# A change to a kernel

A Trainium2 kernel in raw Bass. Each change is traced through the code before it is run; then its result is given, and at the end why.

## The inputs

The reference program's inputs, by name, type and shape:

~~~text
L0_attn_x: float32 [4, 1024, 128]
L0_attn_ln_gamma: float32 [128]
L0_attn_ln_beta: float32 [128]
L0_attn_w_qkv: float32 [128, 384]
L0_attn_b_qkv: float32 [384]
L0_attn_w_out: float32 [128, 128]
L0_attn_b_out: float32 [128]
L0_ffn_Wg_s: float32 [256, 128]
L0_ffn_Wu_s: float32 [256, 128]
L0_ffn_Wd_s: float32 [128, 256]
L0_ffn_Wg: float32 [8, 256, 128]
L0_ffn_Wu: float32 [8, 256, 128]
L0_ffn_Wd: float32 [8, 128, 256]
L0_ffn_Wr: float32 [8, 128]
L0_ffn_rb: float32 [8]
L1_attn_Wq: float32 [2048, 128]
L1_attn_Wk: float32 [2048, 128]
L1_attn_Wv: float32 [2048, 128]
L1_attn_Wo: float32 [128, 2048]
L1_attn_lambda_q1: float32 [8, 128]
L1_attn_lambda_k1: float32 [8, 128]
L1_attn_lambda_q2: float32 [8, 128]
L1_attn_lambda_k2: float32 [8, 128]
L1_attn_rms_scale: float32 [256]
L1_ffn_w_gate: float32 [352, 128]
L1_ffn_w_up: float32 [352, 128]
L1_ffn_w_down: float32 [128, 352]
~~~

## The kernel

This version passes the check below. Parts that the changes do not touch are left out, as marked.

~~~python
import math
from collections import Counter
from contextlib import ExitStack
import concourse.bass as bass
from concourse import mybir
ALU = mybir.AluOpType
ACT = mybir.ActivationFunctionType
AX = mybir.AxisListType.X
F32 = mybir.dt.float32
F32R = mybir.dt.float32r
I32 = mybir.dt.int32
B, T, C = 4, 1024, 128
# ... lines 13 to 22 left out
NTAU = B * 64
# ... lines 24 to 32 left out
    def wait_ge(self, name, value):
        if value > self.seen.get(name, 0):
            self.seen[name] = value
            self.e.wait_ge(self.sems[name], value)
# ... lines 37 to 44 left out
        self.steps, self.clock, self.due, self.bank = [], 0, {}, {}
        self.user, self.before = {}, {}
# ... lines 47 to 49 left out
        self.bank[step] = banks[0]
        self.before[step] = list(dict.fromkeys(self.user[k] for k in banks if k in self.user))
# ... lines 52 to 59 left out
class Tally:
    def __init__(self, plan, signals, read):
# ... lines 62 to 64 left out
        for place, step in enumerate(plan.steps):
# ... lines 66 to 72 left out
    def at(self, name, *step, i=None):
        return name, self.value[name, step] - (0 if i is None else self.by[name, step] - i)
    def now(self, name, *step):
        rises, first, end = self.rises.get(name, []), 0, len(self.rises.get(name, []))
        while first < end:
            mid = (first + end) // 2
            first, end = (mid + 1, end) if rises[mid][0] < self.place[step] else (first, mid)
        return name, rises[first - 1][1] if first else 0
    def freed(self, *step):
        return [self.at(*t) for before in self.plan.before[step] for t in self.read[before[0]](*before[1:])]
RINGED = {"turn_h", "project", "values", "row2", "divide", "turn_o", "out_project", "m_turn_x", "route", "spread",
          "finish", "small2", "fold", "c_turn_x", "c_project", "turn_weights", "turn_down", "d_turn_x", "gate", "up",
          "d_turn_h", "d_down"}
RINGED_ACT = {"turn_h", "project", "row2", "turn_o"}
FOLLOWS = {
# ... lines 88 to 93 left out
    "d_turn_x": lambda j: [(1, ("d_turn_low", j))],
# ... lines 95 to 106 left out
SIGNALS = {
    "one": {"a_z": 1},
    "first": {"a_first_dve": 45, "a_first_pool": 4, "a_first_act": 6, "a_wh": 1, "a_ws": 1},
# ... lines 110 to 145 left out
    "scale": {"c_wsc": 2},
    "fold": {"c_wm_pe": 1, "c_wma": 3, "c_wm": 2, "c_wv": 1},
    "c_turn_x": {"c_xT_pe": 1, "c_xT": 2},
    "c_turn_low": {"c_xTl": 1},
    "keep_x": lambda b, part: {"c_xk": 2, "c_xTl": 2} if part is None else {"c_xk": 1, "c_xTl": 1},
    "c_project": {"c_T_pe": 1, "c_T": 2},
    "c_project_low": {"c_Tl": 1},
    "score": {"c_S": 1, "c_nm": 1},
    "exponent": {"c_ex": 1},
    "combine": lambda n: {"c_cc": 2, "c_D": 2, "c_Dd": 2 if n == NTAU - 1 else 0},
    "turn": {"c_tr": 1, "c_dh": 1},
    "low": {"c_dl": 1},
    "pv": lambda p, part: {"c_pv": 1, "c_yh": 1, "c_yl": 1} if part == 3 else {},
    "output": {"c_og": 1, "c_sq": 1, "c_yg": 1},
    "factor": {"c_f": 2, "c_fp": 1},
    "weigh": {"c_wg": 2},
    "add": lambda u, k: {"c_add": 1} if u < 8 * B - 1 else {"c_last": 2},
    "load_weights": {"d_w": 112},
    "wq": lambda k, i: ON_POOL(i),
    "turn_weights": {"d_wt": 1, "d_wth": 2},
# ... lines 166 to 174 stand in the diff
    "up": {"d_gu": 1, "d_h": 1},
    "hq": lambda j, i: (ON_DVE if j == NJ - 2 else ON_POOL)(i),
    "d_turn_h": {"d_h_pe": 1, "d_hT": 2},
    "d_down": {"d_dn": 1, "d_add": 1, "d_out": 16},
    "l_norm": {"d_ln": 8, "d_lnp": 2},
    "lxq": lambda i, k: (ON_POOL if i else ON_DVE)(k),
    "l_turn_x": {"d_x_pe": 1, "d_xh": 1, "d_xl": 1},
    "l_gate": {"d_gu": 1, "d_sg": 1},
    "l_up": {"d_gu": 1},
# ... lines 184 to 188 left out
READ = {
# ... lines 190 to 206 left out
    "fold": lambda h: [("c_wm", "fold", h)],
    "c_turn_x": lambda *a: [("c_xT", "c_turn_x", *a)],
    "c_project": lambda v: [("c_T", "c_project", v)],
    "score": lambda *a: [("c_ex", "exponent", *a)],
    "turn": lambda *a: [("c_dl", "low", *a)],
    "output": lambda n: [("c_yg", "output", n)],
# ... lines 213 to 219 stand in the diff
    "d_down": lambda j: [("d_add", "d_down", j)],
    "l_turn_x": lambda i: [("d_xl", "l_turn_x", i)],
    "l_gate": lambda i: [("d_g", "l_silu", i)],
    "l_up": lambda i: [("d_h", "l_times", i)],
    "l_down": lambda i: [("d_add", "l_down", i)],
}
def plan_all():
# ... lines 227 to 246 left out
    p.do("first")
# ... lines 248 to 259 left out
    for u in range(NU):
        b, gr = divmod(u, 4)
        s0 = 8 * u
        if gr == 1 and b + 1 < B:
            for i, f in enumerate(norm("x", b + 1) + norm("xn", b + 1)):
# ... lines 265 to 289 left out
    for at, step in zip((2, 3, 4, 5, 8, 9, 15, 16, 17, 18, 24, 26, 30, 32, 36, 46), prepare(0)):
# ... lines 291 to 293 left out
    for s in range(8 * NU + LAG0 + 2):
        for i in range(8):
            um, m = divmod(2 * s + i // 4, 16)
            ue, m_e = divmod(2 * (s - LAG0) + i // 4, 16)
            up, m_p = divmod(2 * (s - LAG0 - 1) + i // 4, 16)
            if um < NU:
                t, half = (m % 4, m // 4) if um == 0 and m < 8 else (m // 2, m % 2)
                on_ring("maxima", um, t, i % 4, half)
            if 0 <= ue < NU:
                p.on([act_ring.take()], "scores", ue, m_e, (i + 2) % 4)
            if i % 4 == 1 and 0 <= up < NU:
                if m_p == 0:
                    p.on([4], "sums", up, m_p)
                else:
                    p.do("sums", up, m_p)
# ... lines 309 to 332 left out
    at = [30, 33, 44, 66, 69, 80, 102, 105]
# ... lines 334 to 388 left out
        at = {NJ - 3: (0, 1, 1.5, 6, 8, 10, 12, 14, 14.5, 18, 19, 20),
              NJ - 2: (0, 1, 1.5, 5, 6, 6.5, 7, 7.5)}.get(j, (0, 1, 1.5, 6, 8, 10, 12, 14, 14.5, 19, 20, 32))
# ... lines 391 to 453 left out
def memory(nc, io):
# ... lines 455 to 460 left out
    def sb(name, shape, dt=F32):
        nonlocal top
        t = put(name, shape, dt, top)
        top += (4 * math.prod(shape[1:]) + 31) // 32 * 32
        return t
    def plain(t):
        name, shape, offset = where[t.name]
        return nc.alloc_sbuf_tensor_at(name + "_f", shape, F32, offset=offset)
# ... lines 469 to 498 left out
    m.hTh = [sb(f"a_hTh{i}", [128, T], F32R) for i in range(2)]
    assert top >= A_EARLY + 16384, top
    m.Ks[0] = sb("a_Ks0", [128, T], F32R)
    m.Qs[0] = sb("a_Qs0", [128, T], F32R)
# ... lines 503 to 506 left out
    m.OT = sb("a_OT", [128, T])
    m.Oa = sb("a_Oa", [128, NT, 128])
    m.Oc = sb("a_Oc", [128, T])
# ... lines 510 to 518 left out
    m.nb = sb("a_nb", [128, NT])
# ... lines 520 to 522 left out
    for i in range(2):
        m.xh[i] = sb(f"b_xh{i}", [128, T], F32R)
        m.xl[i] = sb(f"b_xl{i}", [128, T], F32R)
# ... lines 526 to 545 left out
    m.rr = sb("c_rr", [128, 4, 2])
# ... lines 547 to 560 left out
    m.X = [[sb(f"c_{n}0", [128, T], F32R) for n in ("xth", "xtl")]]
    m.xkh, m.xkl = [sb("c_" + n, [128, T], F32R) for n in ("xkh", "xkl")]
    assert top <= A_EARLY + 16384
    top = free_from
    m.P1 = [[sb(f"c_P0_{i}", [128, T]) for i in range(4)], [sb("c_P1_0", [128, T])]]
    m.X.append([sb(f"c_{n}1", [128, T], F32R) for n in ("xth", "xtl")])
    m.P1[1] += [sb(f"c_P1_{i}", [128, T]) for i in range(1, 4)]
# ... lines 568 to 578 left out
    m.tf = [plain(t[1]) for t in m.t1]
    m.xf = [plain(x[1]) for x in m.X]
    top = gap1
    m.fwh = sb("d_wh", [128, 2, NF], F32R)
    m.fwl = sb("d_wl", [128, 2, NF], F32R)
    m.fwd = sb("d_wd", [128, 3, 128])
    m.fx = sb("d_x", [128, 2, 128])
    m.fxh = sb("d_xh", [128, 2, 128], F32R)
    m.fxl = sb("d_xl", [128, 2, 128], F32R)
    m.fst = sb("d_st", [128, 2, 6])
# ... lines 589 to 596 stand in the diff
    m.tc = sb("d_tc", [128, 2 * NF])
# ... lines 598 to 604 stand in the diff
            v.at("b_hf", "product", NITEM - 1), v.at("b_hl", "halves", NITEM - 1), ("b_sc", v.end["b_sc"]),
            ("b_r", v.end["b_r"]), ("b_cw_act", v.end["b_cw_act"]), ("b_cwd", v.end["b_cwd"])]
def a_early_free(v):
    return [v.at("a_st", "scores", 14, 15, 1), v.at("a_qk_pe", "project", 15, 0, 1),
            v.at("a_v_dve", "values", 3, 1), v.at("a_xn", "residual", 3), v.at("a_hT_pe", "turn_h", 3, 1)]
def a_free(v, *step):
    return [v.at("a_oe", "sums", NU - 1, 7), v.at("a_oe", "sums", NU - 1, 15), v.at("a_st", "scores", NU - 1, 15, 1),
            v.now("a_add", *step), v.now("a_rc", *step)]
def scalar_engine(e, w, v, m):
    at, P = v.at, m.P8
    def bank(*step):
        return P[:, v.plan.bank[step], :]
    def normed(dst, src, t):
        e.activation(dst[:, t, :], src[:, t, :], ACT.Identity, bias=m.nb[:, t:t + 1],
                     scale=m.rs[:, t:t + 1]).then_inc(m.S["a_first_act"])
    def first():
# ... lines 621 to 631 left out
        e.activation(m.wqkh[:, :, :, :], m.wqk[:, :, :, :], ACT.Copy).then_inc(m.S["a_wh"])
# ... lines 633 to 637 left out
        ps = bank("turn_h", b, c)
# ... lines 639 to 659 left out
    def row2(u, c):
        ps, t = bank("row2", u, c), m.mT[u % 2][c]
# ... lines 662 to 664 left out
        e.activation(t[:, 0, :], ps[0:16, 0:128], ACT.Copy).then_inc(m.S["a_mt_act"])
        e.activation(t[:, 1, :].bitcast(F32), ps[0:16, 0:128], ACT.Copy).then_inc(m.S["a_mt_act"])
# ... lines 667 to 671 left out
    def sums(u, hs):
        c, kt = divmod(hs, 8)
        if kt == 7:
# ... lines 675 to 677 left out
            e.activation(m.OT[:, 512 * c:512 * c + 512], P[:, 4, :], ACT.Copy).then_inc(m.S["a_oe"])
    def turn_o(b, r):
# ... lines 680 to 682 left out
        e.activation(m.Oc[:, 512 * r:512 * r + 512], bank("turn_o", b, r), ACT.Copy).then_inc(m.S["a_oc_act"])
    def m_turn_x(b, c):
# ... lines 685 to 690 left out
        e.activation(m.xh[b % 2][:, 512 * c:512 * c + 512], bank("m_turn_x", b, c), ACT.Copy).then_inc(m.S["b_xh"])
# ... lines 692 to 694 left out
    def spread(b):
# ... lines 696 to 698 left out
        e.activation(m.cwT[:, :], bank("spread", b)[0:64, 0:128], ACT.Copy).then_inc(m.S["b_cw_act"])
# ... lines 700 to 706 left out
    def halves(n):
# ... lines 708 to 710 left out
        e.activation(m.hh[n % 4][:, :], m.hf[n % 3][:, :], ACT.Copy).then_inc(m.S["b_hh"])
    def down(n):
        q, k = divmod(n, 2 * NE)
        if k == 2 * NE - 1:
# ... lines 715 to 717 left out
            e.activation(m.yT[:, :], P[:, 6, :], ACT.Copy).then_inc(m.S["b_y"])
# ... lines 719 to 721 left out
    def small2():
        w.wait_ge(*at("c_lam_pe", "small2"))
        e.activation(m.nlam[:, :], bank("small2")[:, 0:8], ACT.Copy, scale=-1.0).then_inc(m.S["c_lmn"])
    def fold(h):
        ps, a = bank("fold", h), m.cstg[h % 2]
# ... lines 727 to 729 left out
        e.activation(m.mhi[:, h, :], ps[:, 0:256], ACT.Copy, scale=float(128.0 ** -0.5)).then_inc(m.S["c_wma"])
        e.activation(m.gh[:, h, 256:384], ps[:, 256:384], ACT.Copy).then_inc(m.S["c_wma"])
        w.wait_ge(*at(f"c_stg{h % 2}", "c_load", h))
        e.activation(m.gh[:, h, 0:256], a[:, 8:10, :].rearrange("p a b -> p (a b)"),
                     ACT.Copy).then_inc(m.S["c_wma"])
    def c_turn_x(b, c):
        ps, cs = bank("c_turn_x", b, c), slice(512 * c, 512 * c + 512)
# ... lines 737 to 744 left out
        e.activation(m.X[b % 2][0][:, cs], ps, ACT.Copy).then_inc(m.S["c_xT"])
        e.activation(m.xf[b % 2][:, cs], ps, ACT.Copy).then_inc(m.S["c_xT"])
    def keep_x(b, part):
# ... lines 748 to 753 left out
        for c in range(2) if part is None else [part]:
            cs = slice(512 * c, 512 * c + 512)
            e.activation(m.xkh[:, cs], xv[:, cs], ACT.Copy).then_inc(m.S["c_xk"])
    def c_project(n):
        ps = bank("c_project", n)
        hi, full = [t[:, :, :].rearrange("p s q -> p (s q)") for t in (m.t1[n % 2][0], m.tf[n % 2])]
# ... lines 760 to 765 left out
        e.activation(hi, ps, ACT.Copy).then_inc(m.S["c_T"])
        e.activation(full, ps, ACT.Copy).then_inc(m.S["c_T"])
    def exponent(n, s):
# ... lines 769 to 771 left out
        if n > 3:
            w.wait_ge(*at("c_tr", "turn", n - 4, 1))
            w.wait_ge(*at("c_D", "combine", n - 4))
# ... lines 775 to 777 left out
        e.activation(m.P1[s][n % 4][:, :], P[:, k:k + 2, :].rearrange("p c k -> p (c k)"), ACT.Exp,
                     bias=m.nm[:, n % 4, s:s + 1],
                     accum_out=m.sm[u % 2][:, s, t:t + 1]).then_inc(m.S["c_ex"])
    def turn(n, half):
        p, o = n // 2, 128 * (n % 2)
        w.wait_ge(*at("c_tr", "turn", n, half))
# ... lines 784 to 787 left out
        e.activation(m.DT[p % 2][0][:, 4 * half:4 * half + 4, o:o + 128],
                     bank("turn", n, half).rearrange("p (t q) -> p t q", t=4), ACT.Copy).then_inc(m.S["c_dh"])
    def pv(p, part):
        if part == 3:
# ... lines 792 to 794 left out
            e.activation(m.Yh[p % 2][:, :], P[:, 6, 0:256], ACT.Copy).then_inc(m.S["c_yh"])
    def output(n):
        u, t = divmod(n, 8)
        ps = bank("output", n)
# ... lines 799 to 806 left out
        e.activation(m.YG[u % 2][:, t, :], ps[:, 256:384], ACT.Copy).then_inc(m.S["c_yg"])
    def weigh(u, k):
        w.wait_ge(*at("c_fp", "factor", u, 0, 8))
        for t in (2 * k, 2 * k + 1):
            w.wait_ge(*at("c_yg", "output", 8 * u + t))
            e.activation(m.YG[u % 2][:, t, :], m.YG[u % 2][:, t, :], ACT.Copy,
                         scale=m.ff[u % 2][:, 2, t:t + 1]).then_inc(m.S["c_wg"])
    def turn_weights(t):
        r = min(128, NF - 128 * t)
        src = bank("turn_weights", t)[:, 0:2 * r].rearrange("p (j r) -> p j r", j=2)
# ... lines 817 to 819 left out
        e.activation(m.fwh[:, :, 128 * t:128 * t + r], src, ACT.Copy).then_inc(m.S["d_wth"])
        e.activation(m.fwf[:, :, 128 * t:128 * t + r], src, ACT.Copy).then_inc(m.S["d_wth"])
    def rows(ps, dst):
        e.activation(dst[:, 0:2, :].rearrange("p j q -> p (j q)"), ps[:, 0:256], ACT.Copy).then_inc(m.S["d_hT"])
        e.activation(dst[0:96, 2, :], ps[0:96, 256:384], ACT.Copy).then_inc(m.S["d_hT"])
# ... lines 825 to 827 left out
    def norm2(j):
        w.wait_ge(*at("d_ln", "norm2", j))
        if j:
            w.wait_ge(*at("d_x_pe", "d_turn_x", j - 1))
        for i in range(2):
            e.activation(m.fx[:, i, :], m.xres[:, 2 * j + i, :], ACT.Identity, bias=m.fnb[:, i:i + 1],
# ... lines 834 to 845 stand in the diff
        w.wait_ge(*at("d_gu", "gate", j, i))
        if j:
            w.wait_ge(*at("d_h_pe", "d_turn_h", j - 1, 1))
        else:
            w.wait_ge(*at("d_h_pe", "turn_down"))
        tanh(bank("gate", j, i), i)
# ... lines 852 to 856 left out
    def l_turn_x(i):
        w.wait_ge(*at("d_x_pe", "l_turn_x", i))
        w.wait_ge(*at("d_gu", "up", NJ - 2, 1))
        e.activation(m.fxh[:, i, :], bank("l_turn_x", i)[:, 0:128], ACT.Copy).then_inc(m.S["d_xh"])
    def l_gate(i):
        w.wait_ge(*at("d_gu", "l_gate", i))
        w.wait_ge(*at("d_h_pe", "d_turn_h", NJ - 2, 1))
        tanh(bank("l_gate", i), i)
    parts = dict(first=first, first_hn=first_hn, turn_h=turn_h, project=project, row2=row2, scores=scores, sums=sums,
# ... lines 866 to 868 left out
                 norm2=norm2, turn_weights=turn_weights,
                 turn_down=turn_down, d_turn_x=d_turn_x, gate=gate, d_turn_h=d_turn_h, l_turn_x=l_turn_x,
# ... lines 871 to 880 left out
def norm_apply(e, w, v, m, who, b, k):
    at = v.at
    src, dst = norm_tiles(m, who, b)
# ... lines 884 to 905 left out
    for t in (2 * k, 2 * k + 1):
        e.tensor_scalar(dst[:, t, :], src[:, t, :], m.mv[:, t, 0:1], m.rs[:, t:t + 1], ALU.subtract,
                        ALU.mult).then_inc(m.S["ln_apply"])
def on_vector(who, b):
    return who == "x1" or (who == "x2" and b == 0)
def quant_tiles(m, kind, j):
    if kind == "wq":
        r = min(128, NF - 128 * j) if j < 3 else 128
        src = m.xn[0:r, 2 * j:2 * j + 2, :].rearrange("p j d -> p (j d)") if j < 3 else m.h[:, 0, :]
        i, first, nb = 0, 0, 16 if j < 3 else 22
    elif kind == "xq":
        r, src, i, first, nb = 128, m.fx[:, :, :].rearrange("p i d -> p (i d)"), 0, 0, 16
    elif kind == "hq":
        r, src, i, first, nb = 128, m.h[:, :, :].rearrange("p i d -> p (i d)"), 1, 0, 44
    elif kind == "lxq":
# ... lines 921 to 927 stand in the diff
def quant_snap(e, w, v, m, kind, j, i):
    _, _, _, tn, tc, _, _ = quant_tiles(m, kind, j)
    sem = "d_qd" if quant_on_vector(kind, j) else "d_qp"
    w.wait_ge(*v.at("d_q", kind, j, 5))
    if i == 7:
        w.wait_ge(*v.at(sem, kind, j, 6))
    e.tensor_tensor(tn, tn, tc, ALU.add if i == 6 else ALU.subtract).then_inc(m.S[sem])
def vector_engine(e, w, v, m):
    at, P = v.at, m.P8
    before_norm = norm_places(v)
    def bank(*step):
        return P[:, v.plan.bank[step], :]
    def first_stats(src, h, done):
        for t in range(4 * h, 4 * h + 4):
            e.bn_stats(m.st[:, t, :], src[:, t, :]).then_inc(m.S["a_first_dve"])
# ... lines 943 to 948 left out
    def first_apply(src, dst, h, power):
        c = slice(4 * h, 4 * h + 4)
        w.wait_ge("a_first_pool", power)
        e.scalar_tensor_tensor(out=m.nb[:, c], in0=m.mv[:, c, 0], scalar=-1.0, in1=m.rs[:, c], op0=ALU.mult,
                               op1=ALU.mult).then_inc(m.S["a_first_dve"])
        for t in (4 * h, 4 * h + 2):
            e.tensor_scalar(dst[:, t, :], src[:, t, :], m.mv[:, t, 0:1], m.rs[:, t:t + 1], ALU.subtract,
                            ALU.mult).then_inc(m.S["a_first_dve"])
    def first():
# ... lines 958 to 972 left out
        e.tensor_tensor(m.wqkl[:, :, :, :], m.wqk[:, :, :, :], m.wqkh[:, :, :, :].bitcast(F32),
                        ALU.subtract).then_inc(m.S["a_ws"])
    def first_hn():
        first_apply(m.xn, m.hn, 1, 4)
    def ln_stats(who, b, k):
        src, _ = norm_tiles(m, who, b)
# ... lines 979 to 986 left out
        for t in (2 * k, 2 * k + 1):
            e.bn_stats(m.st[:, t, :], src[:, t, :]).then_inc(m.S["ln"])
# ... lines 989 to 1007 left out
    def turn_h(b, c):
        cs = slice(512 * c, 512 * c + 512)
        if b == 0:
            w.wait_ge(*at("a_hT_act", "turn_h", b, c))
            e.tensor_tensor(m.hTl[0][:, cs], m.hT[:, cs], m.hTh[0][:, cs].bitcast(F32),
                            ALU.subtract).then_inc(m.S["a_first_dve"])
    def values(b, r):
        dst = m.Vp[b % 2][:, 0:NT * 144].rearrange("p (t h d) -> p t h d", t=NT, d=9)[:, 4 * r:4 * r + 4, :, 0:8]
        src = bank("values", b, r).rearrange("p (t h d) -> p t h d", t=4, d=8)
# ... lines 1017 to 1021 left out
        for i in range(4):
            e.tensor_tensor(dst[:, i], src[:, i], bv, ALU.add).then_inc(m.S["a_v_dve"])
    def project(u, wh, c):
# ... lines 1025 to 1028 left out
        e.tensor_scalar(m.th[q][:, :].bitcast(F32R), m.tq[q][:, :], 1.0, 0.0, ALU.mult, ALU.add).then_inc(s)
        w.wait_ge(*at("a_first_dve", "project", u, wh, c, i=1))
        e.tensor_scalar(m.th[q][:, :], m.th[q][:, :], m.msk[:, wh:wh + 1], 0.0, ALU.mult, ALU.add).then_inc(s)
# ... lines 1032 to 1034 left out
    def maxima(u, t, j, half):
        w.wait_ge(*at("a_max_pe", "maxima", u, t, j, half))
# ... lines 1037 to 1046 left out
    def divide(u, r):
# ... lines 1048 to 1054 left out
        e.tensor_tensor(m.Oa[:, 4 * r:4 * r + 4, 32 * gr:32 * gr + 32].rearrange("p t (j d) -> p t j d", j=4),
                        vw[:, :, :, 0:8], m.rc[r][:, :, :].unsqueeze(3).to_broadcast([128, 4, 4, 8]),
                        ALU.mult).then_inc(m.S["a_on"])
# ... lines 1058 to 1062 left out
    def m_turn_x(b, c):
# ... lines 1064 to 1067 left out
        e.tensor_tensor(m.xl[b % 2][:, cs], bank("m_turn_x", b, c), m.xh[b % 2][:, cs].bitcast(F32),
                        ALU.subtract).then_inc(m.S["b_xl"])
# ... lines 1070 to 1073 left out
    def choose_step(b, k):
# ... lines 1075 to 1087 left out
        elif k in (4, 10):
            one = R[2] if k == 4 else R[4]
            e.tensor_tensor(one, one, W8, ALU.mult).then_inc(s)
# ... lines 1091 to 1094 left out
        elif k == 7:
            e.scalar_tensor_tensor(out=R[3], in0=R[2], scalar=-2.0, in1=R[1], op0=ALU.mult, op1=ALU.add).then_inc(s)
        elif k == 13:
            e.tensor_tensor(R[2], R[2], R[4], ALU.add).then_inc(s)
        else:
            if b:
                w.wait_ge(*at("b_cw_pe", "spread", b - 1))
            e.tensor_tensor(R[5], R[2], R[1], ALU.mult).then_inc(s)
    def product(n):
# ... lines 1104 to 1113 left out
        e.tensor_tensor(m.hf[n % 3][:, :], m.sg[n % 3][:, :], P[:, v.plan.bank["item", n] + 1, :],
                        ALU.mult).then_inc(m.S["b_hf"])
    def halves(n):
# ... lines 1117 to 1119 left out
        e.tensor_tensor(m.hl[n % 4][:, :], m.hf[n % 3][:, :], m.hh[n % 4][:, :].bitcast(F32),
                        ALU.subtract).then_inc(m.S["b_hl"])
# ... lines 1122 to 1126 left out
    def small():
        vw, s = m.lam[:, :, :].rearrange("p (a b) d -> p a b d", b=2), m.S["c_lam"]
        w.wait_ge("c_w0", 32)
        e.tensor_tensor(vw[:, :, 0], vw[:, :, 0], vw[:, :, 1], ALU.mult).then_inc(s)
# ... lines 1131 to 1134 left out
    def small_exp():
        w.wait_ge(*at("c_lam_act", "small_exp"))
        e.scalar_tensor_tensor(out=m.ld[:, :], in0=m.le[:, 0:1], scalar=LI, in1=m.le[:, 1:2], op0=ALU.add,
                               op1=ALU.subtract).then_inc(m.S["c_lam"])
        w.wait_ge(*at("c_lam", "small_exp", i=1))
        e.tensor_scalar(m.dg[:, :], m.ident_t[0:8, 0:8], m.ld[:, 0:1], None, ALU.mult).then_inc(m.S["c_lam"])
    def scale(h):
        w.wait_ge(*at(f"c_stg{h % 2}", "c_load", h))
        w.wait_ge("c_w0", 32)
        for j in range(2):
            e.tensor_scalar(m.cstg[h % 2][:, 6 + j, :], m.cstg[h % 2][:, 6 + j, :], m.rsc[:, j:j + 1], 1.0 - LI,
                            ALU.mult, ALU.mult).then_inc(m.S["c_wsc"])
    def fold(h):
        ps, a = bank("fold", h), m.cstg[h % 2]
# ... lines 1149 to 1151 left out
        e.scalar_tensor_tensor(out=m.mlo[:, h, :], in0=ps[:, 0:256], scalar=float(128.0 ** -0.5),
                               in1=m.mhi[:, h, :].bitcast(F32), op0=ALU.mult, op1=ALU.subtract).then_inc(m.S["c_wm"])
        e.tensor_tensor(m.gl[:, h, 256:384], ps[:, 256:384], m.gh[:, h, 256:384].bitcast(F32),
                        ALU.subtract).then_inc(m.S["c_wm"])
        w.wait_ge(*at("c_wma", "fold", h, i=3))
        e.tensor_tensor(m.gl[:, h, 0:256], a[:, 8:10, :].rearrange("p a b -> p (a b)"),
                        m.gh[:, h, 0:256].bitcast(F32), ALU.subtract).then_inc(m.S["c_wv"])
    def c_turn_low(b, c):
        cs = slice(512 * c, 512 * c + 512)
        w.wait_ge(*at("c_xT", "c_turn_x", b, c))
        e.tensor_tensor(m.X[b % 2][1][:, cs], m.xf[b % 2][:, cs], m.X[b % 2][0][:, cs].bitcast(F32),
                        ALU.subtract).then_inc(m.S["c_xTl"])
    def keep_x(b, part):
        xv = m.xn[:, :, :].rearrange("p t d -> p (t d)")
        for k, c in enumerate(range(2) if part is None else [part]):
            cs = slice(512 * c, 512 * c + 512)
            w.wait_ge(*at("c_xk", "keep_x", b, part, i=k + 1))
            e.tensor_tensor(m.xkl[:, cs], xv[:, cs], m.xkh[:, cs].bitcast(F32),
                            ALU.subtract).then_inc(m.S["c_xTl"])
# ... lines 1171 to 1177 left out
    def combine(n):
# ... lines 1179 to 1181 left out
        e.reciprocal(m.rr[:, n % 4, 0:1], m.sm[u % 2][:, 1, t:t + 1]).then_inc(m.S["c_cc"])
        w.wait_ge(*at("c_cc", "combine", n, i=1))
        if n > 3:
            w.wait_ge(*at("c_D", "combine", n - 4))
        w.wait_ge(*at("c_lmn", "small2"))
        e.tensor_scalar(m.rr[:, n % 4, 1:2], m.sm[u % 2][:, 0, t:t + 1], m.nlam[:, h:h + 1], m.rr[:, n % 4, 0:1],
                        ALU.mult, ALU.mult).then_inc(m.S["c_cc"])
        if n == NTAU - 1:
            p0, p1 = [m.P1[s][n % 4][:, 0:T // 2] for s in range(2)]
            w.wait_ge(*at("c_cc", "combine", n))
            e.tensor_scalar(p1, p1, m.rr[:, n % 4, 1:2], 0.0, ALU.mult, ALU.add).then_inc(m.S["c_Dd"])
            w.wait_ge(*at("c_Dd", "combine", n, i=1))
            e.tensor_tensor(p0, p0, p1, ALU.add).then_inc(m.S["c_Dd"])
    def low(n, half):
        p, o = n // 2, 128 * (n % 2)
        hi, lo = [m.DT[p % 2][l][:, 4 * half:4 * half + 4, o:o + 128] for l in range(2)]
        w.wait_ge(*at("c_dh", "turn", n, half))
        e.tensor_tensor(lo, bank("turn", n, half).rearrange("p (t q) -> p t q", t=4), hi.bitcast(F32),
                        ALU.subtract).then_inc(m.S["c_dl"])
    def pv(p, part):
        if part == 3:
# ... lines 1203 to 1205 left out
            e.tensor_tensor(m.Yl[p % 2][:, :], P[:, 6, 0:256], m.Yh[p % 2][:, :].bitcast(F32),
                            ALU.subtract).then_inc(m.S["c_yl"])
    def factor(u, first, end):
        r = slice(first, end)
# ... lines 1210 to 1213 left out
        e.scalar_tensor_tensor(out=F[:, 0, r], in0=s1, scalar=1e-5, in1=s1, op0=ALU.mult,
                               op1=ALU.mult).then_inc(m.S["c_f"])
        w.wait_ge(*at("c_f", "factor", u, first, end, i=1))
        e.scalar_tensor_tensor(out=F[:, 1, r], in0=q[:, r], scalar=1.0 / 256, in1=F[:, 0, r], op0=ALU.mult,
                               op1=ALU.add).then_inc(m.S["c_f"])
    def add(u, k):
# ... lines 1220 to 1222 left out
        for t in (2 * k, 2 * k + 1):
# ... lines 1224 to 1229 left out
            e.scalar_tensor_tensor(out=xs, in0=m.YG[u % 2][:, t, :], scalar=m.ff[u % 2][:, 2, t:t + 1], in1=xs,
                                   op0=ALU.mult, op1=ALU.add).then_inc(m.S["c_last"])
    def quant(kind, j, i):
        src, mx, sc, tn, tc, r, nb = quant_tiles(m, kind, j)
# ... lines 1234 to 1236 left out
        def wide(ap):
            return ap.unsqueeze(2).to_broadcast([r, nb, 16])
        if i == 0:
# ... lines 1240 to 1244 left out
            elif kind == "xq":
                w.wait_ge(*at("d_xn", "norm2", j))
            elif kind == "hq":
                w.wait_ge(*at("d_h", "up", j, 1))
            elif kind == "lxq":
                w.wait_ge(*at("d_ln", "l_norm", i=7 + j))
            else:
                w.wait_ge(*at("d_h", "l_times", j))
            e.tensor_reduce(mx, blk(src), AX, ALU.max, apply_absolute_value=True).then_inc(s)
# ... lines 1254 to 1259 left out
        if i == 1:
            e.tensor_scalar(sc, mx, 1.0 / 6.0, 1e-12, ALU.mult, ALU.max).then_inc(s)
        elif i == 2:
            e.reciprocal(mx, sc).then_inc(s)
        elif i == 3:
            e.scalar_tensor_tensor(out=blk(tn), in0=blk(src), scalar=1.0 - 2.0 ** -23, in1=wide(mx), op0=ALU.mult,
                                   op1=ALU.mult).then_inc(s)
        elif i == 4:
            e.tensor_scalar(tc.bitcast(I32), tn.bitcast(I32), 0x7F800000, None, ALU.bitwise_and).then_inc(s)
        elif i == 5:
            e.tensor_scalar(tc, tc, 1.0, 1.5 * 2.0 ** 22, ALU.max, ALU.mult).then_inc(s)
        else:
# ... lines 1272 to 1274 left out
            e.tensor_tensor(blk(src), blk(tn), wide(sc), ALU.mult).then_inc(s)
    def turn_weights_low(t):
        r = min(128, NF - 128 * t)
        hi, lo, full = [a[:, :, 128 * t:128 * t + r] for a in (m.fwh, m.fwl, m.fwf)]
        w.wait_ge(*at("d_wth", "turn_weights", t))
        e.tensor_tensor(lo, full, hi.bitcast(F32), ALU.subtract).then_inc(m.S["d_wtl"])
    def norm1(j):
        s = m.S["d_ln"]
        for i in range(2):
            w.wait_ge(*at("c_add", "add", 2 * j + 1, 3))
            e.bn_stats(m.fst[:, i, :], m.xres[:, 2 * j + i, :]).then_inc(s)
        for i in range(2):
            w.wait_ge(*at("d_ln", "norm1", j, i=2 + i))
            e.bn_aggr(m.fmv[:, i, :], m.fst[:, i, :]).then_inc(s)
        w.wait_ge(*at("d_ln", "norm1", j, i=4))
        e.tensor_scalar(m.fvr[:, 0, :], m.fmv[:, :, 1], 1e-5, None, ALU.add).then_inc(s)
    def norm2(j):
# ... lines 1292 to 1303 stand in the diff
    def times_up(ps, i):
        e.scalar_tensor_tensor(out=m.h[:, i, :], in0=m.h[:, i, :], scalar=0.5, in1=ps[:, 0:NF], op0=ALU.mult,
                               op1=ALU.mult).then_inc(m.S["d_h"])
    def gate_factor(j, i):
        w.wait_ge(*at("d_sg", "gate", j, i))
        double_silu(bank("gate", j, i), i)
    def up(j, i):
        w.wait_ge(*at("d_g", "gate_factor", j, i))
        w.wait_ge(*at("d_gu", "up", j, i))
        times_up(bank("up", j, i), i)
# ... lines 1314 to 1318 left out
    def l_norm():
        j, s, two = NJ - 1, m.S["d_ln"], range(2)
# ... lines 1321 to 1323 left out
        for i in two:
            w.wait_ge(*at("d_ln", "l_norm", i=1 + i))
            w.wait_ge(*at("d_xn", "norm2", j - 1))
            e.bn_aggr(m.fmv[:, i, :], m.fst[:, i, :]).then_inc(s)
        for i in two:
            w.wait_ge(*at("d_ln", "l_norm", i=3 + i))
            e.tensor_scalar(m.fvr[:, 0, i:i + 1], m.fmv[:, i, 1:2], 1e-5, None, ALU.add).then_inc(s)
        for i in two:
            w.wait_ge(*at("d_lnp", "l_norm", i=1 + i))
            w.wait_ge(*at("d_x_pe", "d_turn_x", j - 1))
            e.tensor_scalar(m.fx[:, i, :], m.xres[:, 2 * j + i, :], m.fmv[:, i, 0:1], m.fvr[:, 1, i:i + 1],
                            ALU.subtract, ALU.mult).then_inc(s)
    def l_turn_x(i):
        w.wait_ge(*at("d_xh", "l_turn_x", i))
        e.tensor_tensor(m.fxl[:, i, :], bank("l_turn_x", i)[:, 0:128], m.fxh[:, i, :].bitcast(F32),
                        ALU.subtract).then_inc(m.S["d_xl"])
# ... lines 1340 to 1342 left out
    def l_times(i):
        w.wait_ge(*at("d_g", "l_silu", i))
        w.wait_ge(*at("d_gu", "l_up", i))
# ... lines 1346 to 1350 left out
    parts = dict(first=first, first_hn=first_hn, ln_stats=ln_stats, ln_gather=ln_gather, ln_apply=ln_apply,
# ... lines 1352 to 1355 left out
                 combine=combine, low=low, pv=pv, factor=factor, add=add, turn_weights_low=turn_weights_low,
                 norm1=norm1, norm2=norm2, d_turn_low=d_turn_low, gate_factor=gate_factor, up=up, d_down=d_down,
# ... lines 1358 to 1364 left out
def tensor_engine(e, w, v, m):
    at, P, ident = v.at, m.P8, m.ident
    def bank(*step):
        for t in v.freed(*step):
            w.wait_ge(*t)
        return P[:, v.plan.bank[step], :]
    def turn_h(b, c):
        ps = bank("turn_h", b, c)
# ... lines 1373 to 1381 left out
        ps = bank("values", b, r)
# ... lines 1383 to 1388 left out
    def project(u, wh, c):
        b, gr = divmod(u, 4)
        ps = bank("project", u, wh, c)
        cs = slice(512 * c, 512 * c + 512)
        w.wait_ge(*at("a_ws", "first"))
        w.wait_ge(*at("a_hh" if b else "a_first_dve", "turn_h", b, c))
        for i, (a, h) in enumerate(((m.wqkh, m.hTh), (m.wqkh, m.hTl), (m.wqkl, m.hTh))):
            tt = e.matmul(ps, a[:, wh, gr, :], h[b % 2][:, cs], start=(i == 0), stop=(i == 2))
        tt.then_inc(m.S["a_qk_pe"])
    def maxima(u, t, j, half):
        ps, r = bank("maxima", u, t, j, half), slice(32 * j, 32 * j + 32)
        if u == 0:
            w.wait_ge(*at("a_first_dve", "project", 0, 1, half))
        else:
            w.wait_ge(*at("a_qs", "project", u, 1, half))
# ... lines 1404 to 1407 left out
        ps = bank("row2", u, c)
# ... lines 1409 to 1412 left out
        ps, r = bank("scores", u, hs, j), slice(32 * j, 32 * j + 32)
# ... lines 1414 to 1432 left out
        ps = bank("divide", u, r)
# ... lines 1434 to 1438 left out
        ps = bank("turn_o", b, r)
# ... lines 1440 to 1444 left out
        ps = bank("out_project", b, r)
# ... lines 1446 to 1452 left out
        ps = bank("m_turn_x", b, c)
# ... lines 1454 to 1457 left out
    def route(b, c):
        ps = bank("route", b, c)
        w.wait_ge(*at("b_xl", "m_turn_x", b, c))
        w.wait_ge(*at("b_wsplit", "small_weights"))
        for i in range(4):
            cs = slice(512 * c + 128 * i, 512 * c + 128 * i + 128)
            for n, (x, wr) in enumerate(((m.xh, m.wrh), (m.xl, m.wrh), (m.xh, m.wrl))):
# ... lines 1465 to 1467 left out
        ps = bank("spread", b)
        w.wait_ge(*at("b_r", "choose_step", b, 14))
        e.transpose(ps[0:64, 0:128], m.rt[5][:, :, :].rearrange("p t x -> p (t x)"), ident).then_inc(m.S["b_cw_pe"])
    def item(n):
# ... lines 1472 to 1475 left out
        first = v.plan.bank["item", n]
        w.wait_ge(*at("b_xl", "m_turn_x", b, c))
        w.wait_ge(*at("b_wsplit", "split", x))
        for half, ps, s in ((0, P[:, first, :], "b_gate"), (256, P[:, first + 1, :], "b_up")):
            col = half + 128 * i
            for j, (a, h) in enumerate(((m.wh, m.xh), (m.wl, m.xh), (m.wh, m.xl))):
                tt = e.matmul(ps, a[:, x, col:col + 128], h[b % 2][:, cs], start=(j == 0), stop=(j == 2))
            tt.then_inc(m.S[s])
    def down(n):
# ... lines 1485 to 1490 left out
        for j, (a, h) in enumerate(((m.wh, m.hh), (m.wl, m.hh), (m.wh, m.hl))):
# ... lines 1492 to 1495 left out
        ps = bank("finish", q)
# ... lines 1497 to 1501 left out
        ps = bank("small2")
# ... lines 1503 to 1505 left out
        ps, a = bank("fold", h), m.cstg[h % 2]
# ... lines 1507 to 1514 left out
        ps = bank("c_turn_x", b, c)
# ... lines 1516 to 1519 left out
    def c_project(n):
        b, p, h = n // 32, n // 8 % 4, n % 8
        xth, xtl = m.X[b % 2]
        ps = bank("c_project", n)
# ... lines 1524 to 1526 left out
        for s in range(2):
            for i, (a, x) in enumerate(((m.mhi, xth), (m.mlo, xth), (m.mhi, xtl))):
# ... lines 1529 to 1531 left out
    def score(n, s):
# ... lines 1533 to 1537 left out
        ps = P[:, k:k + 2, :]
# ... lines 1539 to 1542 left out
        for i, (a, x) in enumerate(((Th, xth), (Th, xtl), (Tl, xth))):
            for c in range(2):
                tt = e.matmul(ps[:, c, :], a[:, s, qs], x[:, 512 * c:512 * c + 512], start=(i == 0), stop=(i == 2))
        tt.then_inc(m.S["c_S"])
    def turn(n, half):
        ps = bank("turn", n, half)
        if n == NTAU - 1:
            w.wait_ge(*at("c_D" if half else "c_Dd", "combine", n))
        else:
            w.wait_ge(*at("c_D", "combine", n))
        for i in range(4):
            kt = 4 * half + i
            tt = e.transpose(ps[:, 128 * i:128 * i + 128], m.P1[0][n % 4][:, 128 * kt:128 * kt + 128], ident)
        tt.then_inc(m.S["c_tr"])
    def pv(p, part):
        b, half = p // 32, part // 2
        w.wait_ge(*at("c_dl", "low", 2 * p + 1, half))
        w.wait_ge(*at("c_dl", "low", 2 * p, 1))
        if b:
            w.wait_ge(*at("c_xTl", "keep_x", b, half))
        else:
            w.wait_ge(*at("c_xTl", "keep_x", 0, None, i=1 + half))
        if part == 0:
            bank("pv", p, 0)
        for i in range(2):
            kt = 2 * part + i
            for j, (x, l) in enumerate(((m.xkh, 0), (m.xkl, 0), (m.xkh, 1))):
# ... lines 1570 to 1573 left out
    def output(n):
        h, p, qs = n // 2 % 8, n // 2, slice(128 * (n % 2), 128 * (n % 2) + 128)
        w.wait_ge(*at("c_yl", "pv", p, 3))
        ps = bank("output", n)
        for j, (y, g) in enumerate(((m.Yh, m.gh), (m.Yh, m.gl), (m.Yl, m.gh))):
# ... lines 1579 to 1582 left out
        ps = bank("turn_weights", t)
# ... lines 1584 to 1593 left out
        ps = bank("turn_down")
        w.wait_ge(*at("d_q", "wq", 3, 8))
        turn_rows(ps, 0)
    def d_turn_x(j):
        ps = bank("d_turn_x", j)
# ... lines 1599 to 1601 left out
        tt.then_inc(m.S["d_x_pe"])
    def product(ps, i, k):
        w.wait_ge(*at("d_wtl", "turn_weights_low", 2))
        for n, (a, g) in enumerate(((m.fxh, m.fwh), (m.fxh, m.fwl), (m.fxl, m.fwh))):
            tt = e.matmul(ps[:, 0:NF], a[:, i, :], g[:, k, :], start=(n == 0), stop=(n == 2))
        tt.then_inc(m.S["d_gu"])
    def gate(j, i):
        ps = bank("gate", j, i)
        w.wait_ge(*at("d_xl", "d_turn_low", j))
        product(ps, i, 0)
    def up(j, i):
        product(bank("up", j, i), i, 1)
    def d_turn_h(j, i):
        ps = bank("d_turn_h", j, i)
# ... lines 1616 to 1626 left out
        ps = bank("d_down", j)
# ... lines 1628 to 1632 left out
    def l_turn_x(i):
        ps = bank("l_turn_x", i)
        w.wait_ge(*at("d_q", "lxq", i, 8))
        e.transpose(ps[:, 0:128], m.fx[:, i, :], ident).then_inc(m.S["d_x_pe"])
    def l_gate(i):
        ps = bank("l_gate", i)
        w.wait_ge(*at("d_xl", "l_turn_x", i))
# ... lines 1640 to 1643 left out
        ps = bank("l_down", i)
# ... lines 1645 to 1656 left out
def gpsimd_engine(e, w, v, m):
    at = v.at
# ... lines 1659 to 1662 left out
    def first():
# ... lines 1664 to 1695 left out
    def turn_h(b, c):
        cs = slice(512 * c, 512 * c + 512)
        if b:
            w.wait_ge(*at("a_hT_act", "turn_h", b, c))
            if b == 1:
                w.wait_ge(*at("a_ws", "first"))
                w.wait_ge(*at("a_wh", "first"))
            if b > 1:
                w.wait_ge(*at("a_qk_pe", "project", 4 * b - 5, 0, 1))
            e.tensor_tensor(m.hTl[b % 2][:, cs], m.hT[:, cs], m.hTh[b % 2][:, cs].bitcast(F32),
                            ALU.subtract).then_inc(m.S["a_hh"])
    projects = [s[1:] for s in v.plan.steps if s[0] == "project"]
    def project(u, wh, c):
        q, cs = projects.index((u, wh, c)) % 2, slice(512 * c, 512 * c + 512)
        if u or (wh, c) == (0, 1):
            w.wait_ge(*at("a_tq", "project", u, wh, c))
            e.tensor_scalar(m.th[q][:, :].bitcast(F32R), m.tq[q][:, :], 1.0, 0.0, ALU.mult,
                            ALU.add).then_inc(m.S["a_th"])
            w.wait_ge(*at("a_th", "project", u, wh, c, i=1))
            e.tensor_scalar(m.th[q][:, :], m.th[q][:, :], m.msk[:, wh:wh + 1], 0.0, ALU.mult,
# ... lines 1716 to 1721 left out
    def row2_low(u, c):
        t = m.mT[u % 2][c]
        w.wait_ge(*at("a_mt_act", "row2", u, c))
        e.tensor_tensor(t[:, 1, :], t[:, 1, :].bitcast(F32), t[:, 0, :].bitcast(F32),
                        ALU.subtract).then_inc(m.S["a_mt_low"])
    def small_weights():
        w.wait_ge(*at("b_w", "small_load"))
        e.tensor_scalar(m.wrh[:, :], m.wr[:, :], 1.0, 0.0, ALU.mult, ALU.add).then_inc(m.S["b_wsplit"])
        w.wait_ge(*at("b_wsplit", "small_weights", i=1))
        e.tensor_tensor(m.wrl[:, :], m.wr[:, :], m.wrh[:, :].bitcast(F32), ALU.subtract).then_inc(m.S["b_wsplit"])
    def split(n):
        full = m.stg[n % 2][:, :]
        w.wait_ge(*at(f"b_stg{n % 2}", "load", n))
        e.tensor_scalar(m.wh[:, n, :], full, 1.0, 0.0, ALU.mult, ALU.add).then_inc(m.S["b_wsplit"])
        w.wait_ge(*at("b_wsplit", "split", n, i=1))
        e.tensor_tensor(m.wl[:, n, :], full, m.wh[:, n, :].bitcast(F32), ALU.subtract).then_inc(m.S["b_wsplit"])
    def item(n):
        q, k = divmod(n, 2 * NE)
        b, c, x = q // 2, q % 2, k // 2
        if x:
            w.wait_ge(*at("b_sg", "item", n))
            part = 0 if x == 1 else 1 if x < 4 else 2
            w.wait_ge(*at(f"b_cwb{c}_{part}", "load_cw", b, c))
            e.tensor_tensor(m.sg[n % 3][:, :], m.sg[n % 3][:, :], m.cwB[c][:, x - 1, :],
                            ALU.mult).then_inc(m.S["b_sc"])
    def c_project_low(n):
        hi, lo, full = [t[:, :, :].rearrange("p s q -> p (s q)") for t in (*m.t1[n % 2], m.tf[n % 2])]
        w.wait_ge(*at("c_T", "c_project", n))
        e.tensor_tensor(lo, full, hi.bitcast(F32), ALU.subtract).then_inc(m.S["c_Tl"])
    def combine(n):
        p0, p1 = [m.P1[s][n % 4][:, T // 2 if n == NTAU - 1 else 0:T] for s in range(2)]
        w.wait_ge(*at("c_cc", "combine", n))
        e.tensor_scalar(p1, p1, m.rr[:, n % 4, 1:2], 0.0, ALU.mult, ALU.add).then_inc(m.S["c_D"])
        w.wait_ge(*at("c_D", "combine", n, i=1))
        e.tensor_tensor(p0, p0, p1, ALU.add).then_inc(m.S["c_D"])
    def factor(u, first, end):
        F, r = m.ff[u % 2], slice(first, end)
        w.wait_ge(*at("c_f", "factor", u, first, end))
        if u > 1:
            w.wait_ge(*at("c_wg", "weigh", u - 2, 3))
        e.tensor_tensor(F[:, 2, r], F[:, 1, r], m.mh[:, r], ALU.pow).then_inc(m.S["c_fp"])
    def add(u, k):
        b, p = u // 8, u // 2 % 4
        xs = m.xres[:, 8 * b + 2 * p:8 * b + 2 * p + 2, :]
# ... lines 1766 to 1772 left out
    def norm1(j):
        w.wait_ge(*at("d_ln", "norm1", j))
        if j:
            w.wait_ge(*at("d_xn", "norm2", j - 1))
        e.tensor_tensor(m.fvr[:, 1, :], m.fvr[:, 0, :], m.mh[:, 0:2], ALU.pow).then_inc(m.S["d_lnp"])
    def l_norm():
        for i in range(2):
            w.wait_ge(*at("d_ln", "l_norm", i=5 + i))
            e.tensor_tensor(m.fvr[:, 1, i:i + 1], m.fvr[:, 0, i:i + 1], m.mh[:, 0:1],
                            ALU.pow).then_inc(m.S["d_lnp"])
    parts = dict(one=one, first=first, ln_gather=ln_gather, ln_apply=ln_apply, residual=residual,
                 turn_h=turn_h, project=project, row2_low=row2_low, small_weights=small_weights, split=split, item=item,
                 c_project_low=c_project_low, combine=combine,
# ... lines 1786 to 1792 left out
def sync_engine(e, w, v, m, io, out):
    at, S = v.at, m.S
    def load_x(b, s, first=0, end=8):
        e.dma_start(m.xres[:, 8 * b + first:8 * b + end, :],
                    io["x"][b, 128 * first:128 * end].rearrange("(t p) c -> p t c", p=128)).then_inc(S[f"x{s}"], 16)
# ... lines 1798 to 1818 left out
    def load_cw(b, c):
# ... lines 1820 to 1828 left out
        for part, (first, end) in enumerate(((0, 1), (1, 3), (3, 8))):
            for x in range(first, end):
# ... lines 1831 to 1860 left out
    def l_down(i):
        w.wait_ge(*at("d_add", "l_down", i))
        first = 256 * 3 + 128 * i
        e.dma_start(out[B - 1, first:first + 128], m.xres[:, 2 * NJ - 2 + i, :]).then_inc(S["d_out"], 16)
# ... lines 1865 to 1867 left out
    for dst, src in ((m.wqk[:, :, :, :], io["wqk"]), (m.wv[:, :], io["wv"]), (m.wo[:, :], io["wo0"]),
                     (m.bqk[:, :, :], io["bqk"]), (m.msk[:, :], io["msk"]), (m.gb[:, :], io["gb"]),
                     (m.bvo[:, :, :], io["bvo"].broadcast_to([128, 2, 128]))):
        e.dma_start(dst, src).then_inc(S["a_w"], 16)
# ... lines 1872 to 1879 left out
def build(nc, io, out):
    with ExitStack() as ctx:
        v = Tally(plan_all(), SIGNALS, READ)
        m = memory(nc, io)
        m.P8 = ctx.enter_context(nc.psum_tensor("P", [128, 8, 512], F32))
        names = ["id", "mh", "a_w", "b_w", *[f"x{b}" for b in range(B + 1)], *v.end]
        m.S = {n: ctx.enter_context(nc.semaphore(n)) for n in dict.fromkeys(names)}
# ... lines 1887 to 1952 left out
~~~

## The check

Each version is built for the chip and then run in the instruction-level simulator with its race detector on. The run must end, and the outputs must be finite and agree with the reference within bounds. A version can fail by a data race, a semaphore race, a deadlock, NaN or inf, wrong values, a read of memory that it has not written, or a refusal by the build. The simulator fills memory that was never written with NaN and refuses most reads of bytes that still belong to an earlier tile.

## Change 1, to the kernel above

~~~diff
--- before.py
+++ after.py
@@ -166,9 +166,9 @@
     "turn_weights_low": {"d_wtl": 1},
     "turn_down": {"d_h_pe": 1, "d_hT": 2},
     "norm1": {"d_ln": 5, "d_lnp": 1},
-    "norm2": {"d_ln": 1, "d_xn": 2},
+    "norm2": {"d_ln": 2, "d_xn": 2},
     "xq": lambda j, i: ON_POOL(i),
-    "d_turn_x": {"d_x_pe": 1, "d_xh": 2},
+    "d_turn_x": {"d_x_pe": 1, "d_xh": 1},
     "d_turn_low": {"d_xl": 1},
     "gate": {"d_gu": 1, "d_sg": 1},
     "gate_factor": {"d_g": 1},
@@ -213,7 +213,7 @@
     "pv": lambda p, part: [("c_yl", "pv", p, 3)],
     "turn_weights": lambda k: [("d_wth", "turn_weights", k)],
     "turn_down": lambda: [("d_hT", "turn_down")],
-    "d_turn_x": lambda j: [("d_xh", "d_turn_x", j)],
+    "d_turn_x": lambda j: [("d_xl", "d_turn_low", j)],
     "gate": lambda *a: [("d_g", "gate_factor", *a)],
     "up": lambda *a: [("d_h", "up", *a)],
     "d_turn_h": lambda *a: [("d_hT", "d_turn_h", *a)],
@@ -589,8 +589,6 @@
     m.fmv = sb("d_mv", [128, 2, 2])
     m.fvr = sb("d_vr", [128, 2, 2])
     m.fnb = sb("d_nb", [128, 2])
-    m.fmx = [sb(f"d_mx{i}", [128, 44]) for i in range(2)]
-    m.fsc = [sb(f"d_sc{i}", [128, 44]) for i in range(2)]
     assert top <= b_stg, top
     top = gap2
     m.tn = sb("d_tn", [128, 2 * NF])
@@ -598,7 +596,7 @@
     m.h = sb("d_h", [128, 2, NF])
     m.fhT = [sb(f"d_hT{i}", [128, 3, 128]) for i in range(2)]
     assert top <= c_small, top
-    m.fxf, m.fwf = plain(m.fxl), plain(m.fwl)
+    m.fwf = plain(m.fwl)
     return m
 def b_free(v):
     return [v.at("b_dn", "down", NITEM - 1), v.at("b_add", "finish", 2 * B - 1), v.at("b_yt", "finish", 2 * B - 1),
@@ -834,12 +832,11 @@
                          scale=m.fvr[:, 1, i:i + 1]).then_inc(m.S["d_xn"])
     def d_turn_x(j):
         ps = bank("d_turn_x", j)
-        hi, full = [t[:, :, :].rearrange("p i q -> p (i q)") for t in (m.fxh, m.fxf)]
+        hi = m.fxh[:, :, :].rearrange("p i q -> p (i q)")
         w.wait_ge(*at("d_x_pe", "d_turn_x", j))
         if j:
             w.wait_ge(*at("d_gu", "up", j - 1, 1))
         e.activation(hi, ps[:, 0:256], ACT.Copy).then_inc(m.S["d_xh"])
-        e.activation(full, ps[:, 0:256], ACT.Copy).then_inc(m.S["d_xh"])
     def tanh(ps, i):
         e.activation(m.h[:, i, :], ps[:, 0:NF], ACT.Tanh, scale=0.5).then_inc(m.S["d_sg"])
     def gate(j, i):
@@ -921,7 +918,7 @@
         r, src, i, first, nb = 128, m.fx[:, j, :], 0, 8 * j, 8
     else:
         r, src, i, first, nb = 128, m.h[:, j, :], 1, 22 * j, 22
-    return (src, m.fmx[i][0:r, first:first + nb], m.fsc[i][0:r, first:first + nb],
+    return (src, *[m.P8[0:r, 6, at + 64 * i + first:at + 64 * i + first + nb] for at in (256, 384)],
             *[t[0:r, 16 * first:16 * first + 16 * nb] for t in (m.tn, m.tc)], r, nb)
 def quant_on_vector(kind, j):
     return (kind == "hq" and j == NJ - 2) or (kind in ("lxq", "lhq") and j == 0)
@@ -1292,12 +1289,15 @@
         w.wait_ge(*at("d_lnp", "norm1", j))
         if j:
             w.wait_ge(*at("d_xn", "norm2", j - 1))
-        e.scalar_tensor_tensor(out=m.fnb[:, :], in0=m.fmv[:, :, 0], scalar=-1.0, in1=m.fvr[:, 1, :], op0=ALU.mult,
-                               op1=ALU.mult).then_inc(m.S["d_ln"])
+        for i in range(2):
+            e.tensor_scalar(m.fnb[:, i:i + 1], m.fmv[:, i, 0:1], m.fvr[:, 1, i:i + 1], -1.0, ALU.mult,
+                            ALU.mult).then_inc(m.S["d_ln"])
     def d_turn_low(j):
-        hi, lo, full = [t[:, :, :].rearrange("p i q -> p (i q)") for t in (m.fxh, m.fxl, m.fxf)]
+        hi, lo = [t[:, :, :].rearrange("p i q -> p (i q)") for t in (m.fxh, m.fxl)]
         w.wait_ge(*at("d_xh", "d_turn_x", j))
-        e.tensor_tensor(lo, full, hi.bitcast(F32), ALU.subtract).then_inc(m.S["d_xl"])
+        if j:
+            w.wait_ge(*at("d_gu", "up", j - 1, 1))
+        e.tensor_tensor(lo, bank("d_turn_x", j)[:, 0:256], hi.bitcast(F32), ALU.subtract).then_inc(m.S["d_xl"])
     def double_silu(ps, i):
         e.scalar_tensor_tensor(out=m.h[:, i, :], in0=m.h[:, i, :], scalar=1.0, in1=ps[:, 0:NF], op0=ALU.add,
                                op1=ALU.mult).then_inc(m.S["d_g"])
~~~

### Trace

**Step 1. The diff in order.**
- SIGNALS: `norm2` raises `d_ln` by 2 instead of 1. `d_turn_x` raises `d_xh` by 1 instead of 2.
- READ: the bank of `d_turn_x` is freed by `("d_xl", "d_turn_low", j)` instead of `d_xh`.
- `memory`: `m.fmx` and `m.fsc` (SBUF, 4 x 44 floats) are gone, and so is `m.fxf`, the plain view of `m.fxl`.
- ScalarE `d_turn_x`: only `hi` is written, with no full copy.
- `quant_tiles`: mx and sc become `m.P8[0:r, 6, ...]`, that is PSUM bank 6, columns 256 and up for mx and 384 and up for sc.
- VectorE `norm2`: two `tensor_scalar` ops on [P,1] columns replace one `scalar_tensor_tensor`.
- VectorE `d_turn_low`: it reads the PSUM bank directly, with a wait on `d_gu` when `j` is nonzero.

**Step 2. `norm2` counts and values.** Two increments match `"d_ln": 2`. `norm1` raises 2 + 2 + 1 = 5, which is unchanged. The ScalarE reader waits `at("d_ln", "norm2", j)`, the full value, so both columns of `fnb` are written. The value is mean * rstd * -1, the same as before. Pointer scalar `m.fvr[:, 1, i:i+1]` is [P,1] fp32 in SBUF, guarded by `d_lnp`. Overwriting `fnb` for trip j = 1 waits `d_xn` of trip 0, which ScalarE raises after reading both columns. This closes.

**Step 3. `d_turn_x` and `d_turn_low`.** ScalarE raises `d_xh` once, matching 1. VectorE waits `at("d_xh", "d_turn_x", j)`, so its PSUM read follows ScalarE's read of the same bank and they do not collide. Input `ps[:, 0:256]` is the only PSUM input; `hi` is SBUF. TensorE's next use of that bank goes through `freed`, which now waits `d_xl`. That increment follows `d_xh`, so both readers are finished.

Is `fxl` overwritten while `up(j-1, 1)` still reads it? The added wait on `d_gu` covers `up` j-1, 1. For j = 0 no earlier product exists. Could the later release make a cycle? `d_turn_low` is a follower of `d_turn_x` at distance 1 in `FOLLOWS`. Its waits are on earlier work, and the printed lines give no cycle.

In `l_turn_x`, ScalarE waits `d_gu` for `up`, NJ-2, 1 before raising `d_xh`, and VectorE waits that `d_xh` before writing `fxl`. This is in order.

**Step 4. Ranges and legality of the new mx and sc.** For i = 0 and nb up to 22, mx is 256..277 and sc is 384..405. For i = 1 and nb = 44, mx is 320..363 and sc is 448..491. All of it is below 512, and no two ranges overlap. Row counts are r = 128 or less.

Operands on VectorE:
- `tensor_reduce` goes SBUF to PSUM, fp32.
- i = 1 and i = 2 go PSUM to PSUM with one input.
- i = 3 reads `blk(src)` in SBUF and `wide(mx)` in PSUM.
- The last step reads `tn` in SBUF and `wide(sc)` in PSUM.

There is never a second PSUM tensor input, and all writes are 4-byte. `quant_snap`, which can run on GpSimd, touches only `tn` and `tc`, both SBUF. `m.P8` is set in `build` after `memory` and before the engines. Each read of mx or sc follows its VectorE write; some of the waits between them stand in lines left out. The operands are legal.

**Step 5. Who else uses bank 6?** In the c phase, `pv` does. ScalarE has `e.activation(m.Yh[p % 2][:, :], P[:, 6, 0:256], ...)` and VectorE has `P[:, 6, 0:256]` for `Yl`. TensorE accumulates `pv` there, four parts of two kt and three products each. The bytes 0:256 and 256:492 are disjoint, but the bank and all four quadrants are the same. The Trainium skill's PSUM page says TensorE writing while VectorE reads or writes one bank x quadrant raises `PSUM_COLLISION` even at disjoint columns, so guards must go by bank.

Would `pv`'s start clear the quant data? It clears only written-bits, not data, and VectorE reads ignore the bits. The values alone are not the fault.

**Step 6. Do quant steps overlap `pv` in time?** `l_down` stores rows 768 + 128 i of the last batch from `xres` 2 NJ - 2 + i, so tile 30 gives NJ = 16. `norm1(0)` waits `c_add` of `add(1, 3)`, that is u = 1, the end of n = 15. NTAU = 256, so p runs to 127. The xq and hq steps for j = 0 may begin after about p = 7, while roughly 120 `pv` groups remain. Trip j = 7 needs u = 15, n up to 127, again with half of `pv` to come. Only j = 15 needs `add(31, ...)`, after the last `pv`.

**Step 7. Is there an order between them?** TensorE `pv(p, part)` waits:
- `c_dl` for `low` 2p+1 and 2p
- `c_xTl`
- at part 0, `bank("pv", p, 0)`, whose release is `[("c_yl", "pv", p, 3)]` of the earlier group

None names `d_q`. For xq and hq, VectorE quant waits `d_xn`, `d_h` or its own `d_q` and `d_qp` or `d_qd`. None names a `pv` completion for the current group.

Does VectorE program order help? It orders a quant step before the next `low`, and hence before a later `pv` part waiting on that `low`. A quant step issued after `low(2p+1, 1)` and before the VectorE part of `pv(p, 3)` has nothing keeping it from the matmuls of `pv(p)`, which run exactly then. With 6 bank-6 steps (0 to 3 and the last, reads included) for each of two quants in about 15 trips, all would need to fall after one group's `Yl` and before a VectorE increment that TensorE waits for ahead of the following group's matmuls.

**Step 8. Correction to step 7 and the ScalarE side.** The steps touching bank 6 are i = 0, 1, 2, 3 and 8, so five rather than six. There are thus about 150 accesses for xq and hq. ScalarE's `Yh` read of bank 6 waits on `pv` and has no wait on `d_q` in its printed lines, so it can meet a quant access too. The exact placement in `plan_all` is left out. A placement confining all of them is not indicated by any changed line, since the diff leaves `plan_all` untouched and was preceded by SBUF-resident mx and sc that needed no such placement.

**Step 9. Tail.** After the last `pv`, whether the rings hand bank 6 to tail steps stands in lines left out. It could only add conflicts.

**Step 10. Weighing.** Counts, legality and the direct PSUM read in `d_turn_low` hold. The move of mx and sc into `pv`'s bank leaves VectorE accesses unordered with TensorE matmul writes and the ScalarE read in bank 6. The forecast is a PSUM bank conflict reported as a data race. The remaining doubt is whether the detector works by bank and whether the unseen plan keeps them apart.

Verdict before the run: it fails with a data race (chance of passing: 24 in 100).

### Result

The version failed with a data race.

~~~text
PsumBankConflict: PSUM bank conflict (core 0): DVE WRITE(P) and the earlier PE WRITE(P) both use PSUM bank 6, partitions 0-31, and nothing orders them: the earlier instruction is PE instruction #5486 and engine DVE is only synchronized with PE instructions through #5461.
Prior Instruction I-29552 :  PE Matmult out=[dt.float32@P_set+3072:[[4096, 128], [1, 256]]] in=[dt.float32r@c_DT1_0_196_set+768:[[2048, 128], [1, 256]], dt.float32r@c_xkh_178_set+384:[[1024, 128], [1, 128]]] start_tensor_calc=False stop_tensor_calc=False tile_size=(128, 128) tile_position=(0, 0) 
Current Instruction I-13349 : DVE TensorReduce wait:S[b_cwd]>=512 out=[dt.float32@P_set+3328:[[4096, 128], [1, 16]]] in=[dt.float32@xn_56_set:[[1024, 128], [16, 16], [1, 16]]] op=AluOpType.max axis=AxisListType.X apply_absolute_value=True  update:S[d_q]++1
~~~

## Trying a fix

Steps 5 and 7 found it: P_set+3328 is bank 6, column 256, mx; PE #5486 is the `pv` matmul at +3072. The DVE `TensorReduce` is synchronized only through #5461. Reading `xn`, it is a `wq` quant. Private SBUF for mx and sc removes the conflict for every kind.

~~~diff
--- before.py
+++ after.py
@@ -590,4 +590,6 @@
     m.fvr = sb("d_vr", [128, 2, 2])
     m.fnb = sb("d_nb", [128, 2])
+    m.fmx = [sb(f"d_mx{i}", [128, 44]) for i in range(2)]
+    m.fsc = [sb(f"d_sc{i}", [128, 44]) for i in range(2)]
     assert top <= b_stg, top
     top = gap2
@@ -919,5 +921,5 @@
     else:
         r, src, i, first, nb = 128, m.h[:, j, :], 1, 22 * j, 22
-    return (src, *[m.P8[0:r, 6, at + 64 * i + first:at + 64 * i + first + nb] for at in (256, 384)],
+    return (src, m.fmx[i][0:r, first:first + nb], m.fsc[i][0:r, first:first + nb],
             *[t[0:r, 16 * first:16 * first + 16 * nb] for t in (m.tn, m.tc)], r, nb)
 def quant_on_vector(kind, j):
~~~

Quant steps no longer touch PSUM, so bank 6 returns to its earlier users. The SBUF layout is that of the passing kernel. The direct PSUM read in `d_turn_low`, its `d_xl` release and the split `norm2` stay. The remaining risk is the later bank release: left-out ring placement could make TensorE wait for a `d_xl` that sits behind work needing TensorE. The printed distance of 1 in `FOLLOWS` makes that unlikely. Chance of passing: 88 in 100.

The patched version passed the check.

The pass confirms that the only fault the check saw was the quant statistics sharing `pv`'s bank; the patched version was not run on a chip. The patch cures it without adding a wait. It gives up the move of mx and sc into PSUM, and keeps the split `norm2` and the direct read in `d_turn_low`, which the same run covers.

## Why change 1 failed

The deciding rule is conflict by bank and partitions, not by address. The check applies it, and the Trainium skill's PSUM page states it. Before the change mx and sc lay in SBUF, so no order between `pv` and the quant steps was needed.

A chip would be at risk too (not run): that page reports `PSUM_COLLISION` for such a pair of writes and says the VectorE write is mostly dropped.

The trace in hindsight. Steps 5 and 7 decided it, and both hold on that point.

As regards hq, step 6's "The xq and hq steps for j = 0 may begin after about p = 7" gives only a lower bound. `up` comes through `product`, which waits `d_wtl` of the last weight tile. Those weights are quantised in `m.xn` (the load's own waits are left out).

The trace never listed wq, the kind whose operands the message shows. Step 5 also calls 0:256 and 256:492 bytes; they are fp32 columns. Step 8's guess about `plan_all` rested on left-out lines. The first run settles both doubts of step 10: the detector works by bank, and the plan does not keep the users apart. The `Yh` conflict of step 8 is gone from the patched version too.

To carry over. When scratch moves from SBUF into spare columns of a PSUM bank, list every user of that bank on another engine and find what orders the two, by a wait or a chain of waits, in each direction and for each kind of caller, here the weight quantisation as well as the activations. Disjoint columns do not separate two engines in one bank and quadrant.
